# A change to a kernel

A Trainium2 kernel in Tile for eight cores. Each change is traced through the code before it is run; then its result is given, and at the end why.

## The inputs

From the reference program:

~~~python
kernel_name = 'mk_adj_preln_d1_adj_r2_febfc6'
_drawn_inputs = setup_float32
def setup_float32(seed: int=0):
    np.random.seed(seed)
    _w = jnp.asarray
    def _rec_inputs():
        import jax
        import jax.numpy as jnp
        _gk = jax.random.key(0)
        x = -0.0005207 + 1.001 * jax.random.normal(jax.random.fold_in(_gk, 1), (4096, 128), jnp.float32)
        _w = (1.0 + jnp.arange(4096, dtype=jnp.float32)) ** (-0.5)
        _w = _w / _w.mean()
        _pij = jnp.clip(0.000976562 * _w[:, None] * _w[None, :], 0.0, 1.0)
        _a = jax.random.uniform(jax.random.fold_in(_gk, 2), (4096, 4096)) < _pij
        _a = jnp.logical_or(_a, jnp.eye(4096, dtype=bool))
        _af = _a.astype(jnp.float32)
        adj = _af
        return (x, adj)
    x, adj = _rec_inputs()
    def _L0_gnn_setup():
        import jax, jax.numpy as jnp
        import numpy as np
        EPS = 1e-08
        NEG = -10000000000.0
        def _l2norm(v):
            n = jnp.sqrt(jnp.sum(v * v, axis=-1, keepdims=True))
            return v / jnp.maximum(n, EPS)
        key = jax.random.key(0)
        k1, k2, k3 = jax.random.split(key, 3)
        N, M, D = (4096, 4096, 128)
        x = jax.random.normal(k1, (N, D), dtype=jnp.float32)
        y = jax.random.normal(k2, (M, D), dtype=jnp.float32)
        adj = (jax.random.uniform(k3, (N, M)) < 0.02).astype(jnp.float32)
        adj = adj.at[jnp.arange(N), jnp.arange(N) % M].set(1.0)
        return {'x': x, 'y': y, 'adj': adj}
    _L0_gnn_all = _L0_gnn_setup()
    _L0_gnn_in = {k: v for k, v in _L0_gnn_all.items() if k in ('y',)}
    del _L0_gnn_all
    return {'x': x, 'adj': adj, 'L0_gnn_y': _L0_gnn_in['y']}
def setup_float32(seed=0):
    import zlib
    import numpy as np
    out = dict(_drawn_inputs(seed))
    spreads = {}
    factors = {}
    for name, (base, spread) in spreads.items():
        noise = np.random.default_rng([zlib.crc32(name.encode()), seed]).standard_normal(out[name].shape)
        drawn = base * np.exp(spread * noise) if base else spread * noise
        out[name] = jnp.asarray(drawn.astype(out[name].dtype))
    for name, factor in factors.items():
        out[name] = (out[name] * factor).astype(out[name].dtype)
    return out
def setup_inputs():
    return {k: jnp.asarray(v).astype(jnp.bfloat16) for k, v in setup_float32(0).items()}
~~~

## The kernel

This version passes the check below.

~~~python
import math
from concourse import mybir
from concourse.libnrt import PhysicalAddress, get_dma_mask_from_physical, logical_to_physical_core_id
from concourse.masks import make_identity
BF = mybir.dt.bfloat16
F32 = mybir.dt.float32
ALU = mybir.AluOpType
ACTF = mybir.ActivationFunctionType
N, D, R = 4096, 128, 8
Q = N // R
J = Q // 128
T = N // 128
NY = 4
TY = T // NY
LC = NY - 1
TA = 4
GROUPS = (((0, 2), (2, 2), (4, 4)), ((0, 2), (2, 2), (4, 4)))
LAST = TY
HALF = LAST // 2
STEPS = T - LAST + 2 * HALF
NA = (T - LAST) // TA
TINY = 2.0 ** -60
def input_shard_spec():
    return {
        "x": (("core_a", "core_b", "hbm"), None),
        "adj": (("core_a", "core_b", "hbm"), None),
    }
def kernel(tc, ins, outs):
    nc = tc.nc
    with (
        tc.sbuf_pool(name="const", bufs=1) as cp,
        tc.sbuf_pool(name="work", bufs=10) as wp,
        tc.psum_pool(name="ps_acc", bufs=1) as pacc,
        tc.psum_pool(name="ps_s", bufs=3) as pss,
        tc.psum_pool(name="ps_m", bufs=2) as psm,
    ):
        with tc.manual_schedule():
            body(tc, nc, ins["x"], ins["adj"], ins["L0_gnn_y"], outs[0], cp, wp, pacc, pss, psm)
def body(tc, nc, x, adj, y, out, cp, wp, pacc, pss, psm):
    x_sb = cp.tile([128, J, D], BF, name="x_sb")
    kT = [cp.tile([128, 1, TY * 128], BF, name=f"kT{c}") for c in range(LC)]
    adjT = [cp.tile([128, TA, Q], BF, name=f"adjT{c}") for c in range(NA)]
    adjH = [cp.tile([128, LAST, 256], BF, name=f"adjH{h}") for h in range(2)]
    yb = [cp.tile([128, TY, D + 1], BF, name=f"yb{c}") for c in range(NY)]
    nc.sync.dma_start(out=x_sb[:].rearrange("p (h i) d -> p h i d", h=2),
                      in_=x[:, :].rearrange("(h p i) d -> p h i d", h=2, p=128))
    def load_keys(c):
        nc.sync.dma_start_transpose(out=kT[c][:], in_=y[c * TY * 128:(c + 1) * TY * 128, :])
    def load_mask(a):
        nc.sync.dma_start_transpose(out=adjT[a][:], in_=adj[:, a * TA * 128:(a + 1) * TA * 128])
    def load_rows(g):
        k, n = LC * TY + g * h0, h0
        nc.sync.dma_start(out=yb[LC][:, g * n:g * n + n, 0:D], in_=y[k * 128:(k + n) * 128, :].rearrange("(u p) d -> p u d", p=128))
    h0 = TY // 2
    nc.vector.memset(yb[LC][:, :, D:D + 1], 2.0)
    for c in range(LC):
        load_keys(c)
    load_mask(0)
    load_mask(1)
    load_rows(0)
    load_mask(2)
    load_rows(1)
    for a in range(3, NA):
        load_mask(a)
    for h in range(2):
        nc.sync.dma_start_transpose(out=adjH[h][:], in_=adj[h * 256:h * 256 + 256, NA * TA * 128:])
    nc.scalar.preload_act_table_set("natural_log_exp_and_others")
    zeros = cp.tile([128, Q], BF, name="zeros")
    nc.vector.memset(zeros[:], 0.0)
    every = [[cp.tile([128, n, 2, D], BF, name=f"every{h}{k}") for k, (_, n) in enumerate(GROUPS[h])] for h in range(2)]
    mine = [e[0][:, 0] for e in every]
    for e in every[0]:
        nc.vector.memset(e[:], 0.0)
    ident = cp.tile([128, 128], BF, name="ident")
    make_identity(nc, ident[:])
    ones = cp.tile([128, 1], BF, name="ones")
    nc.gpsimd.memset(ones[:], 1.0)
    mean_w = cp.tile([128, 128], BF, name="mean_w")
    nc.gpsimd.memset(mean_w[:], TINY / N)
    fall = cp.tile([128, D + 1], BF, name="fall")
    nc.gpsimd.memset(fall[:, D:D + 1], 2.0 * TINY)
    ln_half = cp.tile([128, 1], F32, name="ln_half")
    nc.gpsimd.memset(ln_half[:], -math.log(2.0))
    half = cp.tile([128, TY], F32, name="half")
    nc.gpsimd.memset(half[:], -0.5)
    for c in range(LC):
        nc.gpsimd.memset(yb[c][:, :, D:D + 1], 2.0)
    for e in every[1]:
        nc.gpsimd.memset(e[:], 0.0)
    st = cp.tile([128, J, 6], F32, name="st")
    mv = cp.tile([128, J, 2], F32, name="mv")
    veps = cp.tile([128, J], F32, name="veps")
    vs = cp.tile([128, J], F32, name="vs")
    ss = cp.tile([128, J], F32, name="ss")
    lnq = cp.tile([128, J], F32, name="lnq")
    rq = cp.tile([128, J], F32, name="rq")
    rstd = cp.tile([128, J], F32, name="rstd")
    cc = cp.tile([128, J, D], BF, name="cc")
    cs = cp.tile([128, J, D], BF, name="cs")
    qn = cp.tile([128, J, D], BF, name="qn")
    qT = cp.tile([128, 2, 128, 2], BF, name="qT")
    sq = [cp.tile([128, TY * 128], BF, name=f"sq{c}") for c in range(LC)]
    kn = cp.tile([128, TY, D], BF, name="kn")
    knT = cp.tile([128, TY, 128], BF, name="knT")
    ssn = cp.tile([128, TY], F32, name="ssn")
    lnk = cp.tile([128, 2 * TY], F32, name="lnk")
    sqn = cp.tile([128, TY, D], BF, name="sqn")
    misc = pacc.tile([128, 512], F32, name="misc")
    ssk, ymb = misc[:, 0:T], misc[:, 128:128 + D]
    kn_ps = misc[:, 256:512].bitcast(BF).rearrange("p (u k) -> p u k", k=128)
    ssm = cp.tile([128, T], F32, name="ssm")
    rk = cp.tile([128, T], F32, name="rk")
    banks = [pacc.tile([128, 512], F32, name=f"acc{h}") for h in range(2)]
    accA, accB = (b[:, 0:2 * (D + 1)].rearrange("p (i d) -> p i d", i=2) for b in banks)
    acc = [accA[:, 0], accA[:, 1], accB[:, 0], accB[:, 1]]
    base = cp.tile([128, J, D], F32, name="base")
    ysum = cp.tile([128, TA, D], F32, name="ysum")
    ysv = cp.tile([128, TA, D], BF, name="ysv")
    ysumb = cp.tile([128, D], BF, name="ysumb")
    z = cp.tile([128, J], F32, name="z")
    zd = cp.tile([128, J, 128], BF, name="zd")
    r = cp.tile([128, J], F32, name="r")
    yps, ss_, es, ps_ = {}, {}, {}, {}
    done, ahead, exped = 0, 3, 0
    def warm(n):
        w = pss.tile([128, Q], F32, name="s_ps", tag="s")
        for _ in range(n):
            nc.tensor.matmul(w[:], zeros[:, 0:128], zeros[:], start=True, stop=True)
    def square(c, eng, lo=0, hi=TY):
        s = slice(lo * 128, hi * 128)
        eng.tensor_mul(sq[c][:, s], kT[c][:, 0, s], kT[c][:, 0, s])
    def key_sums(c, lo=0, hi=TY):
        for u in range(lo, hi):
            t = c * TY + u
            nc.tensor.matmul(ssk[:, t:t + 1], sq[c][:, u * 128:(u + 1) * 128], ones[:], start=True, stop=True)
    def key_floor(c, lo=0, hi=TY):
        s = slice(c * TY + lo, c * TY + hi)
        nc.vector.tensor_scalar(ssm[:, s], ssn[:, lo:hi] if c == LC else ssk[:, s], 1e-16, None, ALU.max)
    def key_norms(c, lo=0, hi=TY):
        s = slice(c * TY + lo, c * TY + hi)
        key_floor(c, lo, hi)
        nc.gpsimd.tensor_tensor(rk[:, s], ssm[:, s], half[:, 0:hi - lo], ALU.pow)
    def late_norms(lo, hi):
        nonlocal exped
        nc.scalar.activation(lnk[:, 0:hi - lo], ssm[:, lo:hi], ACTF.Ln)
        exped += 1
        exps(exped)
        nc.scalar.activation(rk[:, lo:hi], lnk[:, 0:hi - lo], ACTF.Exp, scale=-0.5)
    def y_transpose(c, lo=0, hi=TY):
        if lo == 0 and c < 2:
            yps[c] = psm.tile([128, TY, 128], BF, name="yps", tag="m")
        elif lo == 0:
            yps[c] = banks[c - 2][:].bitcast(BF).rearrange("p (u d) -> p u d", u=TY)
        for u in range(lo, hi):
            nc.tensor.transpose(yps[c][:, u, :], kT[c][:, 0, u * 128:(u + 1) * 128], ident[:])
    def y_evac(c, lo=0, hi=TY):
        nc.vector.tensor_copy(yb[c][:, lo:hi, 0:D], yps[c][:, lo:hi, :])
    def y_half(c, i):
        return yb[c][:, i * TA:(i + 1) * TA, 0:D]
    def sum_y(c, i):
        nc.gpsimd.tensor_add(ysum[:], ysum[:], y_half(c, i))
    def row_sums(u):
        v = yb[LC][:, u, 0:D]
        nc.vector.scalar_tensor_tensor(sqn[:, u], v, 1.0, v, ALU.mult, ALU.mult, accum_out=ssn[:, u:u + 1])
    def scale_rows(g):
        u = slice(g * h0, g * h0 + h0)
        nc.gpsimd.tensor_mul(kn[:, u], yb[LC][:, u, 0:D], rk[:, LC * TY:][:, u].unsqueeze(2).broadcast_to([128, h0, D]))
    def row_transpose(g):
        for u in range(h0):
            nc.tensor.transpose(kn_ps[:, u], kn[:, g * h0 + u, :], ident[:])
    def row_evac(g):
        nc.vector.tensor_copy(knT[:, g * h0:g * h0 + h0], kn_ps)
    warm(8)
    square(0, nc.gpsimd, 0, h0)
    def query_norm(h):
        c = slice(2 * h, 2 * h + 2)
        nc.vector.tensor_max(ss[:, c], ss[:, c], vs[:, c])
        nc.scalar.activation(lnq[:, c], ss[:, c], ACTF.Ln, scale=65536.0)
    def query_scale(h):
        c = slice(2 * h, 2 * h + 2)
        nc.scalar.activation(rq[:, c], lnq[:, c], ACTF.Exp, scale=-0.5)
    for h in range(2):
        for j in (2 * h, 2 * h + 1):
            nc.vector.bn_stats(st[:, j, :], x_sb[:, j, :])
        for j in (2 * h, 2 * h + 1):
            nc.vector.bn_aggr(mv[:, j, :], st[:, j, :])
        for j in (2 * h, 2 * h + 1):
            nc.vector.tensor_scalar(cc[:, j, :], x_sb[:, j, :], mv[:, j, 0:1], 0.0, ALU.subtract, ALU.max)
            if j == 2:
                query_norm(0)
            if j < 3:
                nc.scalar.activation(cs[:, j, :], cc[:, j, :], ACTF.Square, accum_out=ss[:, j:j + 1])
        nc.vector.tensor_scalar(vs[:, 2 * h:2 * h + 2], mv[:, 2 * h:2 * h + 2, 1], 1e-5, 1e-16, ALU.add, ALU.mult)
    query_scale(0)
    nc.vector.scalar_tensor_tensor(cs[:, 3, :], cc[:, 3, :], 1.0, cc[:, 3, :], ALU.mult, ALU.mult, accum_out=ss[:, 3:4])
    y_transpose(0, 0, 6)
    key_sums(0, 0, h0)
    query_norm(1)
    query_scale(1)
    y_transpose(0, 6, TY)
    qps = [pss.tile([128, 2 * J, 128], BF, name="qps", tag="s") for _ in range(2)]
    y_transpose(1)
    nc.vector.tensor_scalar(qn[:, 0, :], cc[:, 0, :], rq[:, 0:1], None, ALU.mult)
    key_norms(0, 0, h0)
    for j in range(1, J):
        nc.vector.tensor_scalar(qn[:, j, :], cc[:, j, :], rq[:, j:j + 1], None, ALU.mult)
        if j == 1:
            nc.vector.tensor_scalar_add(veps[:], mv[:, :, 1], 1e-5)
    for j in range(J):
        nc.tensor.transpose(qps[j // 2][:, j % 2, :], qn[:, j, :], ident[:])
    square(0, nc.vector, h0, TY)
    nc.scalar.activation(qT[:, 0].rearrange("d p i -> d i p"), qps[0][:, 0:2], ACTF.Copy, scale=256.0)
    nc.vector.tensor_scalar(qT[:, 1], qps[1][:, 0:2].rearrange("d i p -> d p i"), 256.0, None, ALU.mult)
    square(1, nc.gpsimd, 0, h0)
    nc.scalar.activation(rstd[:], veps[:], ACTF.Ln)
    nc.scalar.activation(rstd[:], rstd[:], ACTF.Exp, scale=-0.5, bias=ln_half[:])
    qTf = qT[:].rearrange("d h p i -> d (h p i)")
    def unit(t):
        v = t - (T - LAST)
        return v // HALF, T - LAST + 2 * (v % HALF)
    def scores(t):
        pool, tag = (psm, "m") if t >= 4 and (t - 4) % 5 in (0, 4) else (pss, "s")
        s_ps = pool.tile([128, Q], F32, name="s_ps", tag=tag)
        if t < T - LAST:
            u = t % TY
            nc.tensor.matmul(s_ps[:], kT[t // TY][:, 0, u * 128:(u + 1) * 128], qTf, start=True, stop=True)
        else:
            h, k = unit(t)
            for m in range(2):
                nc.tensor.matmul(s_ps[:, m * 256:m * 256 + 256], knT[:, k % TY + m], qTf[:, h * 256:h * 256 + 256], start=True, stop=True)
        ss_[t] = s_ps
    def exps(t):
        es[t] = wp.tile([128, Q], BF, name="e")
        ps_[t] = wp.tile([128, 2, 128, 2], BF, name="p")
        nc.scalar.activation(es[t][:], ss_[t][:], ACTF.Exp, scale=rk[:, t:t + 1] if t < T - LAST else 1.0)
    def mask(t):
        p = ps_[t][:].rearrange("k m p i -> k m (p i)")
        if t < T - LAST:
            a = adjT[t // TA][:, t % TA].rearrange("k (m q) -> k m q", m=2)
        else:
            h, k = unit(t)
            a = adjH[h][:, k - T + LAST:k - T + LAST + 2]
        nc.vector.tensor_mul(p, es[t][:].rearrange("k (m q) -> k m q", m=2), a)
    def pv(t):
        for m in range(2):
            h, k = (m, t) if t < T - LAST else unit(t)
            if t >= T - LAST:
                k += m
            for i in range(2):
                nc.tensor.matmul(acc[2 * h + i], ps_[t][:, m, :, i], yb[k // TY][:, k % TY, :],
                                 start=(t == 0 and i == 0), stop=(k == T - 1), skip_group_check=True)
    def residual(j):
        nc.vector.scalar_tensor_tensor(base[:, j, :], cc[:, j, :], rstd[:, j:j + 1], x_sb[:, j, :], ALU.mult, ALU.add)
    def empty_rows():
        for h, a in enumerate((accA, accB)):
            nc.vector.tensor_scalar(z[:, 2 * h:2 * h + 2], a[:, :, D], 1e-6, None, ALU.is_lt)
    def finish(j):
        nc.vector.scalar_tensor_tensor(mine[j // 2][:, j % 2], acc[j][:, 0:D], r[:, j:j + 1], base[:, j, :], ALU.mult, ALU.add)
    es[0] = wp.tile([128, Q], BF, name="e")
    ps_[0] = wp.tile([128, 2, 128, 2], BF, name="p")
    s0 = [pss.tile([128, Q], F32, name="s_ps", tag="s") for _ in range(2)]
    for h in range(2):
        nc.tensor.matmul(s0[h][:, 0:256], kT[0][:, 0, 0:128], qTf[:, h * 256:h * 256 + 256], start=True, stop=True)
        nc.scalar.activation(es[0][:, h * 256:h * 256 + 256], s0[h][:, 0:256], ACTF.Exp, scale=rk[:, 0:1])
        if not h:
            key_sums(0, h0, TY)
            y_transpose(2)
    scores(1)
    scores(2)
    scores(3)
    y_evac(0)
    key_norms(0, h0, TY)
    y_evac(2)
    square(2, nc.gpsimd, 0, h0)
    def lead(t):
        nonlocal ahead, exped
        while ahead < min(STEPS - 1, t + (4 if t < 4 or 24 < t < 27 else 5 if t < 25 else 3)):
            ahead += 1
            scores(ahead)
        while exped < min(STEPS - 1, t + 1):
            exped += 1
            exps(exped)
    for t in range(STEPS - HALF):
        lead(t)
        mask(t)
        if t == 0:
            square(1, nc.vector, h0, TY)
        if t in (1, 2):
            y_evac(1, (t - 1) * h0, t * h0)
        for u in {5: (0,), 6: (1,), 7: (2,), 8: (3,), 9: (4,), 10: (5, 6), 11: (7,)}.get(t, ()):
            row_sums(u)
        if t == 8:
            key_floor(2)
            key_floor(LC, 0, h0)
            sum_y(1, 0)
        if t == 10:
            late_norms(2 * TY, LC * TY + h0)
            scale_rows(0)
            sum_y(1, 1)
        if t == 12:
            key_floor(LC, h0, TY)
        if t == 14:
            late_norms(LC * TY + h0, T)
            scale_rows(1)
            sum_y(LC, 1)
        if t in (14, 18):
            row_transpose((t - 14) // 4)
        if t in (15, 19):
            row_evac((t - 15) // 4)
        if t == 14:
            nc.vector.tensor_add(ysv[:], y_half(2, 0), y_half(2, 1))
        if t == 17:
            nc.vector.tensor_add(ysv[:], ysv[:], y_half(LC, 0))
        if t == 18:
            nc.gpsimd.tensor_add(ysum[:], ysum[:], ysv[:])
            nc.gpsimd.tensor_add(ysum[:, 0:2], ysum[:, 0:2], ysum[:, 2:4])
            nc.gpsimd.tensor_add(ysumb[:], ysum[:, 0], ysum[:, 1])
            nc.gpsimd.tensor_mul(zd[:], ident[:].unsqueeze(1).broadcast_to([128, J, 128]), z[:].unsqueeze(2).broadcast_to([128, J, 128]))
        while done < t - (1 if t < 4 or t > 19 else 2) + 1:
            pv(done)
            done += 1
            if done == 15:
                empty_rows()
        if t == 1:
            key_sums(1)
            key_norms(1)
            square(2, nc.gpsimd, h0, TY)
            nc.gpsimd.tensor_add(ysum[:], y_half(0, 0), y_half(0, 1))
        if t == 7:
            key_sums(2)
        if 20 <= t < 20 + J:
            residual(t - 20)
        if t == 23:
            nc.tensor.matmul(ymb, mean_w[:], ysumb[:], start=True, stop=True)
        if t == 25:
            nc.vector.tensor_copy(fall[:, 0:D], ymb)
    def fallback(j):
        nc.tensor.matmul(acc[j], zd[:, j, :], fall[:], start=False, stop=False, skip_group_check=True)
    o = out[:, :].rearrange("(r h p i) d -> h p r i d", p=128, h=2, i=2)
    with tc.collective(replica_groups=[list(range(R))], shared_outs=[e[:, int(not k):] for ev in every for k, e in enumerate(ev)], sems=sum(map(len, GROUPS)),
                       alternate_barrier_sems=True) as cc_:
        fallback(0)
        fallback(1)
        pv(STEPS - HALF - 1)
        for t in range(STEPS - HALF, STEPS):
            lead(t)
            mask(t)
            if t == STEPS - HALF:
                fallback(2)
                fallback(3)
            if t == STEPS - HALF + 1:
                nc.vector.reciprocal(r[:, 0:2], accA[:, :, D])
                finish(0)
            if t == STEPS - 1:
                finish(1)
            pv(t)
        nc.vector.reciprocal(r[:, 2:4], accB[:, :, D])
        finish(2)
        finish(3)
        for arm in tc.SwitchCoreId([mybir.EngineType.Pool, mybir.EngineType.SP], n=256):
            rank = arm.logical % R
            chip = [logical_to_physical_core_id(arm.logical - rank + i, arm.node_id_4, trn_type="TRN2") for i in range(R)]
            masks = [get_dma_mask_from_physical(p, chip[0]) for p in chip]
            sems = iter(cc_.sems)
            pieces = [(every[h][k], *g, next(sems)) for h in range(2) for k, g in enumerate(GROUPS[h])]
            if rank:
                to = PhysicalAddress.from_phys(chip[0])
                for h in range(2):
                    for e, first, n, sem in pieces[h * len(GROUPS[0]):][:len(GROUPS[h])]:
                        if first <= rank < first + n:
                            for i in range(2):
                                cc_.remote_dma(e[:, rank - first, i], mine[h][:, i], remote_sem=sem, pid=to.pnc, routing_id=to.rid,
                                               dma_engine_mask=masks[rank])
            else:
                cc_.wait_entry_barrier(synchronizes=[e[:, int(not first):] for e, first, *_ in pieces])
                for e, first, n, sem in pieces:
                    lo = int(not first)
                    cc_.wait_inc(sem, 2 * sum(m.bit_count() for m in masks[first + lo:first + n]), acquire=[e[:, lo:]])
                for h in range(2):
                    for e, first, n, sem in pieces[h * len(GROUPS[0]):][:len(GROUPS[h])]:
                        nc.sync.dma_start(out=o[h][:, first:first + n], in_=e[:])
~~~

## The check

Each version is built for the chip and then run in the instruction-level simulator with its race detector on. The run must end, and the outputs must be finite and agree with the reference within bounds. A version can fail by a data race, a semaphore race, a deadlock, NaN or inf, wrong values, a read of memory that it has not written, or a refusal by the build. The simulator fills memory that was never written with NaN and refuses most reads of bytes that still belong to an earlier tile. Tile gives a tile its slot at its first write; tiles of one tag take their slots in the order in which the code first writes them, while other ready work may be reordered; a deadlock over slots is found when the kernel is built.

## Change 1, to the kernel above

~~~diff
--- before.py
+++ after.py
@@ -57,10 +57,11 @@
         load_keys(c)
     load_mask(0)
     load_mask(1)
+    load_mask(2)
     load_rows(0)
-    load_mask(2)
+    load_mask(3)
     load_rows(1)
-    for a in range(3, NA):
+    for a in range(4, NA):
         load_mask(a)
     for h in range(2):
         nc.sync.dma_start_transpose(out=adjH[h][:], in_=adj[h * 256:h * 256 + 256, NA * TA * 128:])
@@ -274,7 +275,7 @@
     square(2, nc.gpsimd, 0, h0)
     def lead(t):
         nonlocal ahead, exped
-        while ahead < min(STEPS - 1, t + (4 if t < 4 or 24 < t < 27 else 5 if t < 25 else 3)):
+        while ahead < min(STEPS - 1, t + (4 if t < 4 or 20 < t < 27 else 5 if t < 21 else 3)):
             ahead += 1
             scores(ahead)
         while exped < min(STEPS - 1, t + 1):
@@ -287,29 +288,30 @@
             square(1, nc.vector, h0, TY)
         if t in (1, 2):
             y_evac(1, (t - 1) * h0, t * h0)
-        for u in {5: (0,), 6: (1,), 7: (2,), 8: (3,), 9: (4,), 10: (5, 6), 11: (7,)}.get(t, ()):
+        for u in {10: (0,), 11: (1,), 12: (2,), 13: (3,), 14: (4,), 15: (5,), 16: (6, 7)}.get(t, ()):
             row_sums(u)
         if t == 8:
             key_floor(2)
-            key_floor(LC, 0, h0)
             sum_y(1, 0)
         if t == 10:
-            late_norms(2 * TY, LC * TY + h0)
+            late_norms(2 * TY, LC * TY)
+        if t == 13:
+            key_norms(LC, 0, h0)
             scale_rows(0)
             sum_y(1, 1)
-        if t == 12:
+        if t == 16:
             key_floor(LC, h0, TY)
-        if t == 14:
+        if t == 17:
             late_norms(LC * TY + h0, T)
             scale_rows(1)
             sum_y(LC, 1)
-        if t in (14, 18):
-            row_transpose((t - 14) // 4)
-        if t in (15, 19):
-            row_evac((t - 15) // 4)
+        if t in (17, 20):
+            row_transpose((t - 17) // 3)
+        if t in (18, 21):
+            row_evac((t - 18) // 3)
         if t == 14:
             nc.vector.tensor_add(ysv[:], y_half(2, 0), y_half(2, 1))
-        if t == 17:
+        if t == 16:
             nc.vector.tensor_add(ysv[:], ysv[:], y_half(LC, 0))
         if t == 18:
             nc.gpsimd.tensor_add(ysum[:], ysum[:], ysv[:])
@@ -328,8 +330,8 @@
             nc.gpsimd.tensor_add(ysum[:], y_half(0, 0), y_half(0, 1))
         if t == 7:
             key_sums(2)
-        if 20 <= t < 20 + J:
-            residual(t - 20)
+        if 4 <= t < 4 + J:
+            residual(t - 4)
         if t == 23:
             nc.tensor.matmul(ymb, mean_w[:], ysumb[:], start=True, stop=True)
         if t == 25:
~~~

### Trace

1. Hunks in order.
   - Load hunk: `load_mask(2)` and `load_mask(3)` each move ahead of a `load_rows` call, and the loop becomes `range(4, NA)`. Touches adjT[2], adjT[3], yb[3] and the SP queue.
   - `lead` hunk: depth becomes 4 for t = 21..24 (was 5). Touches tag "s" (3 slots) and tag "m" (2 slots).
   - Row chain: `row_sums` moves to t = 10..16. The `ssm`/`rk` columns 24..27 now come from `key_norms(LC, 0, h0)` at t = 13, and columns 28..31 at t = 16/17. Touches ssn, ssm, lnk, rk and kn.
   - `row_transpose` at t = 17, 20 and `row_evac` at t = 18, 21. Touches kn_ps (in the misc bank) and knT.
   - `ysv` second add moves to t = 16; `sum_y(1, 1)` to 13, `sum_y(LC, 1)` to 17.
   - `residual` moves from t = 20..23 to t = 4..7. Touches base, cc, rstd, x_sb.

2. Constants: Q = 512, J = 4, T = 32, TY = 8, LC = 3, h0 = 4, LAST = 8, HALF = 4, STEPS = 32, NA = 6. The main loop runs t = 0..27; the collective runs t = 28..31.

3. Loads. Explicit masks are 0, 1, 2, 3 and the loop adds 4, 5, so every adjT[a] is written exactly once. `load_rows(0)` still writes yb[3][:, 0:4, 0:128] and `load_rows(1)` writes 4..7. Could a changed transpose order put two transposing streams in flight? All use `nc.sync.dma_start_transpose`, which is one stream; the Trainium skill's DMA page makes the hazard one between streams and says a transpose next to ordinary DMAs needs nothing. Readers of each buffer come later in the code and are tracked: mask(8) reads adjT[2], mask(12) reads adjT[3], row_sums(0) reads yb[3]. Closed.

4. Lookahead. At t = 19, `t + 5` gives ahead = 24; at t = 20 it is 25; t = 21 gives 25, so nothing new; t = 22 gives 26; t = 23 gives 27; t = 24 gives 28; t = 25 gives 29; t = 26 gives 30; t = 27 gives 30; t = 28 gives 31. `exps(t + 1)` always has its scores, since ahead >= t + 3. No KeyError in `ss_`.

5. Slots. Does any order of scores exceed five buffers? At lead(20), scores(25) is emitted while exps has been emitted through 20. Live tiles are 21..25. The m tiles are those with (t - 4) % 5 in (0, 4): 4, 8, 9, 13, 14, 18, 19, 23, 24, 28, 29. In 21..25 that gives m = 23, 24 and s = 21, 22, 25, exactly 2 and 3. Any five consecutive numbers hold two m and three s. The depth of 4 afterwards needs less. Each new score waits only for an exps already emitted earlier, so no slot cycle arises. Closed.

6. Key tile 2 norms. `key_sums(2)` at t = 7, `key_floor(2)` at t = 8 writes ssm[16:24], and `late_norms(2 * TY, LC * TY)` at t = 10 reads 16..23 and writes lnk[0:8] and rk[16:24]. Its inner `exps` raises exped from 11 to 12; scores(12) exists because ahead is 15. rk[12] was written by `key_norms(1)`. exps(16), the first reader of rk[16], is emitted at t = 15. Closed.

7. First row half. By t = 13 the dictionary has run u = 0, 1, 2 at 10, 11, 12, and u = 3 at 13, above the `if t == 13` block. `key_norms(LC, 0, h0)` has s = 24..27; `key_floor` picks `ssn[:, lo:hi] if c == LC`, so it reads ssn[0:4], all written. The `pow` takes ssm[24:28] and half[:, 0:4], both [128, 4] in SBUF, F32. Is it legal on GpSimd? No PSUM operand occurs, and the instruction form matches the one used for ssm columns 0..3 with the same width. half holds -0.5, so the value is the inverse square root that Ln/Exp previously gave. `scale_rows(0)` then reads rk[24:28] on the same engine. GpSimd's cores do not barrier one another, but each partition is read where it was written, and Tile tracks the dependency too.

8. Second row half. row_sums: u = 4 at 14, 5 at 15, 6 and 7 at 16. `key_floor(LC, h0, TY)` at t = 16 stands below that loop and reads ssn[4:8], complete. `late_norms(28, 32)` at t = 17 reads ssm[28:32], written at 16. Its inner exps raises exped from 18 to 19; ahead is 22 and rk[19] dates from t = 10, so exps(19) is fed. lnk[0:4] is rewritten by ACT well after its earlier reader. `scale_rows(1)` follows and reads rk[28:32]. lead(18) then emits no exps, and lead(19) emits exps(20). Closed.

9. Early exps and the work slots: tags e and p have ten each. At t = 17 e tiles reach 19; p[t] is released after pv, which trails mask by at most two steps here. About five are live. No exhaustion.

10. Transposes. t = 17 gives index 0, t = 20 gives (20 - 17) // 3 = 1; evac t = 18 gives 0, t = 21 gives 1. `row_transpose(0)` reads kn[0:4] from t = 13; `row_transpose(1)` reads kn[4:8] from t = 17. kn_ps holds four 128-column bf16 blocks in 256 fp32 words; the second fill at t = 20 follows the first evac at 18, a WAR pair on one tile.

11. Does any score read knT too early? scores(24), k = 24, reads knT 0, 1 at lead(19), after row_evac(0) at 18. scores(25), k = 26, reads knT 2, 3 at lead(20). scores(26), k = 28, reads knT 4, 5 at lead(22), after row_evac(1) at 21. Under the old depth of 5, lead(21) would have emitted scores(26) before the evac in the same trip; the new `20 < t < 27` prevents exactly that. scores(27), k = 30, comes at lead(23). scores(28..31) repeat with h = 1. Closed by the lead line.

12. A cross-engine cycle? scores(24) on PE waits on DVE's row_evac(0), which follows mask(18), which needs exps(18) and scores(18), all earlier. scores(26) waits on row_evac(1) behind mask(21), needing exps(21) and scores(21), also earlier. Every wait points back in program order, so no cycle forms.

13. misc bank. ssk's last read is at t = 8 on DVE; transposes write at 17 and 20, evacs read at 18 and 21, and ymb is written at 23 and read at 25. `start=True` clears bits, not data, and nothing accumulates in misc. PE writes and DVE reads in the bank are serialized by Tile's tracking.

14. y sums. GpSimd: ysum set at t = 1, with (1,0) at 8, (1,1) at 13, (3,1) at 17. DVE: ysv = (2,0) + (2,1) at 14, plus (3,0) at 16. At t = 18 both merge. All eight halves appear once; y_evac(1) ended at t = 2.

15. residual(0..3) at t = 4..7 reads cc, rstd and x_sb. rstd's Ln and Exp are emitted before the main loop, cc is finished there too, and none is rewritten later. base has one writer per j, read only by `finish`. The deleted t = 20 block carried no wait used elsewhere. z still comes from `empty_rows` at done = 15, reached at t = 16, before zd at 18.

16. Weighing. No fault found. The riskiest access is scores(26) reading knT[4:6], one trip after its evac; the reduced depth in `lead` orders it. The next risk is ssn[3] and ssn[6:8] read in the trip that writes them, ordered by the loop's position above the `if` blocks. The forecast is a pass.

Verdict before the run: it passes the check (chance of passing: 94 in 100).

### Result

The version passed the check.

## Why change 1 passed

A near version read memory that it had not written, or went out of bounds:

~~~text
concourse.bass_interp.WorkerFailure: Worker process crashed during simulation: 1 (exit code 1), 2 (exit code 1), 3 (exit code 1), 4 (exit code 1), 5 (exit code 1), 6 (exit code 1), 7 (exit code 1), 8 (exit code 1)
Worker 1 raised RuntimeError: Attempt to read data for sbuf tensor knT_191 (id: 51) accessed memory that's uninitialized
(The other workers' errors are in this exception's `raised`, and on stderr.)
~~~

From that version to this one:

~~~diff
--- before.py
+++ after.py
@@ -276,5 +276,5 @@
     def lead(t):
         nonlocal ahead, exped
-        while ahead < min(STEPS - 1, t + (4 if t < 4 or 24 < t < 27 else 5 if t < 25 else 3)):
+        while ahead < min(STEPS - 1, t + (4 if t < 4 or 20 < t < 27 else 5 if t < 21 else 3)):
             ahead += 1
             scores(ahead)
@@ -289,5 +289,5 @@
         if t in (1, 2):
             y_evac(1, (t - 1) * h0, t * h0)
-        for u in {10: (0,), 11: (1,), 12: (2,), 13: (3,), 15: (4,), 16: (5, 6), 17: (7,)}.get(t, ()):
+        for u in {10: (0,), 11: (1,), 12: (2,), 13: (3,), 14: (4,), 15: (5,), 16: (6, 7)}.get(t, ()):
             row_sums(u)
         if t == 8:
@@ -300,14 +300,14 @@
             scale_rows(0)
             sum_y(1, 1)
+        if t == 16:
+            key_floor(LC, h0, TY)
         if t == 17:
-            key_floor(LC, h0, TY)
-        if t == 18:
             late_norms(LC * TY + h0, T)
             scale_rows(1)
             sum_y(LC, 1)
-        if t in (17, 21):
-            row_transpose((t - 17) // 4)
-        if t in (18, 22):
-            row_evac((t - 18) // 4)
+        if t in (17, 20):
+            row_transpose((t - 17) // 3)
+        if t in (18, 21):
+            row_evac((t - 18) // 3)
         if t == 14:
             nc.vector.tensor_add(ysv[:], y_half(2, 0), y_half(2, 1))
~~~

The weakest place is `scores(26)`. `unit(26)` gives k = 28, so its two matmuls read `knT[:, 4]` and `knT[:, 5]`, which only `row_evac(1)` writes. The code decides the case: `lead(t)` stands at the top of each trip and `row_evac` below it, and a read placed before the first write has no producer to wait for.

In the passing version, `4 if t < 4 or 20 < t < 27` keeps `ahead` at 25 in trip 21. `row_evac(1)` is emitted in that trip, since `t in (18, 21)`. `lead(22)` then emits `scores(26)`, and `lead(23)` emits `scores(27)`, which reads blocks 6 and 7.

The near version kept depth 5 up to t = 24 and had `if t in (18, 22)`. Its `lead(21)` emitted `scores(26)` a trip before the evacuation. The message names `knT_191` as uninitialized but not the reader; `scores(26)` is likely the first one.

Both edits are needed. With depth 5 and evacuation at 21, `lead(21)` still comes first; with depth 4 and evacuation at 22, `lead(22)` does (neither combination run). The kernel before the change evacuated at 19, so depth 5 was safe there.

On a chip. No chip run of this version is shown, and a pass in the simulator leaves that open.

The trace in hindsight. The forecast was right. Step 11 decided it, placing `scores(26)` at `lead(22)` after the evacuation at 21.

Step 4 is false in "since ahead >= t + 3": at t = 29 `ahead` is capped at 31, which is t + 2. The scores exist anyway.

Step 5 is false in "Any five consecutive numbers hold two m and three s": 1 to 5 hold one m tile (4) and four s tiles. The first trips look ahead by four, so that window is never live at once. Its "Each new score waits only for an exps already emitted earlier" is also too wide: `scores(4)` takes the "m" slot that `yps[0]` held, so it waits for `y_evac(0)`, which is likewise emitted earlier.

The build settles the slot question; the pass settles the values of the `pow` on columns 24 to 27 and the earlier residuals for the simulator only.

To carry over. When a producer inside a software-pipelined loop is moved later, compute the trip in which the lookahead emits each consumer, and check that the write to that block is emitted in an earlier trip or above the lookahead call.
